# A change to a kernel

A Trainium2 kernel in raw Bass. Each change is traced through the code before it is run; then its result is given, and at the end why.

## The inputs

From the reference program:

~~~python
kernel_name = 'mk_gnn_resnorm_d1_gnn_r8_fc685f'
_drawn_inputs = setup_inputs
def setup_inputs(seed: int=0):
    np.random.seed(seed)
    _w = jnp.asarray
    def _rec_inputs():
        import jax
        import jax.numpy as jnp
        _gk = jax.random.key(seed)
        x = -8.776e-05 + 1 * jax.random.normal(jax.random.fold_in(_gk, 1), (6250, 512), jnp.float32)
        src = jax.random.randint(jax.random.fold_in(_gk, 2), (100000,), 0, 6250, jnp.int32)
        dst = jax.random.randint(jax.random.fold_in(_gk, 3), (100000,), 0, 6250, jnp.int32)
        _o = jnp.argsort(dst, stable=True)
        src = src[_o]
        dst = dst[_o]
        return (x, src, dst)
    x, src, dst = _rec_inputs()
    def _L0_gnn_setup():
        import jax, jax.numpy as jnp
        import numpy as np
        N_NODES = 1250
        N_EDGES = 20000
        D_IN = 512
        D_HID = 1024
        key = jax.random.key(seed)
        ks = jax.random.split(key, 8)
        feat = jax.random.normal(ks[0], (N_NODES, D_IN), dtype=jnp.float32)
        W1 = jax.random.normal(ks[1], (D_IN, D_HID), dtype=jnp.float32) * (1.0 / np.sqrt(D_IN))
        b1 = jnp.zeros((D_HID,), dtype=jnp.float32)
        W2 = jax.random.normal(ks[2], (D_HID, D_IN), dtype=jnp.float32) * (1.0 / np.sqrt(D_HID))
        b2 = jnp.zeros((D_IN,), dtype=jnp.float32)
        eps = jnp.zeros((1,), dtype=jnp.float32)
        src = jax.random.randint(ks[3], (N_EDGES,), 0, N_NODES, dtype=jnp.int32)
        dst = jax.random.randint(ks[4], (N_EDGES,), 0, N_NODES, dtype=jnp.int32)
        return {'feat': feat, 'W1': W1, 'b1': b1, 'W2': W2, 'b2': b2, 'eps': eps, 'src': src, 'dst': dst}
    _L0_gnn_all = _L0_gnn_setup()
    _L0_gnn_in = {k: v for k, v in _L0_gnn_all.items() if k in ('W1', 'b1', 'W2', 'b2', 'eps')}
    del _L0_gnn_all
    return {'x': x, 'src': src, 'dst': dst, 'L0_gnn_W1': _L0_gnn_in['W1'], 'L0_gnn_b1': _L0_gnn_in['b1'], 'L0_gnn_W2': _L0_gnn_in['W2'], 'L0_gnn_b2': _L0_gnn_in['b2'], 'L0_gnn_eps': _L0_gnn_in['eps']}
def setup_inputs(seed=0):
    import zlib
    import numpy as np
    out = dict(_drawn_inputs(seed))
    spreads = {'L0_gnn_b1': (0.0, 0.392), 'L0_gnn_b2': (0.0, 0.27)}
    factors = {}
    for name, (base, spread) in spreads.items():
        noise = np.random.default_rng([zlib.crc32(name.encode()), seed]).standard_normal(out[name].shape)
        drawn = base * np.exp(spread * noise) if base else spread * noise
        out[name] = jnp.asarray(drawn.astype(out[name].dtype))
    for name, factor in factors.items():
        out[name] = (out[name] * factor).astype(out[name].dtype)
    return out
~~~

## The kernel

This version passes the check below. Parts that the changes do not touch are left out, as marked.

~~~python
from contextlib import ExitStack
import concourse.bass as bass
from concourse import mybir
F32 = mybir.dt.float32
F32R = mybir.dt.float32r
I32 = mybir.dt.int32
ALU = mybir.AluOpType
ACT = mybir.ActivationFunctionType
AX = mybir.AxisListType
P = 128
N = 6250
E = 100000
D = 512
HID = 1024
TN = 125
TILES = N // TN
GROUPS = TILES // 2
SLOTS = 16
WIN = SLOTS * P
AHEAD = 3
TC = D // P
HC = HID // P
# ... lines 23 to 25 left out
ROW = 160
RP = 125
BLK = E // (ROW * RP)
GT = 125
# ... lines 30 to 35 left out
QN = 32
QUARTERS = 4
# ... lines 38 to 42 left out
PLACES = AT[3] + LAST[3] - FIRST[3] + 1
BOUNDS = TILES * QUARTERS
BHALF = BOUNDS // 2
FRONT = -1
BACK = SLOTS
HALF = TILES // 2
SHARED = 4
MARGIN = 16
SCAN = MARGIN + HALF + 1
BATCHES = ((0, 3, 7, 11), (4, 8, 12, 13), (1, 5, 9, 14), (2, 6, 10, 15))
# ... lines 53 to 56 left out
NB = len(BATCHES)
STEPS = 2 * NB
assert sorted(k for b in BATCHES for k in b) == list(range(SLOTS))
assert (sorted(qk for b in SUMS for qk in b if qk[1] not in (FRONT, BACK))
        == [(q, k) for q in range(QUARTERS) for k in range(FIRST[q], LAST[q] + 1)])
L1_SHARE = (0, 24, 34, 34, 4, 0, 0, 0)
L2_SHARE = (0, 0, 0, 0, 6, 12, 17, 13)
assert sum(L1_SHARE) == L1_PRODUCTS and sum(L2_SHARE) == L2_PRODUCTS
# ... lines 65 to 74 stand in the diff
    neigh = nc.dram_tensor("neigh", (N, D), F32, kind="Internal").ap()
    one_pair = nc.dram_tensor("one_pair", (TILES + AHEAD, 2 * WIN), I32, kind="Internal").ap()
    pairs = nc.dram_tensor("pairs", (E + WIN, 2), I32, kind="Internal").ap()
    with ExitStack() as ctx:
# ... lines 79 to 82 left out
        def sem(name):
            return ctx.enter_context(nc.semaphore(name))
# ... lines 85 to 87 left out
        shared = sb("shared", [P, SHARED, D], F32)
        onehot = sb("onehot", [P, 2, PLACES, QN], F32)
        onehot_shared = sb("onehot_shared", [P, 4, 2, QN], F32)
        place_shared = sb("place_shared", [P, TILES + AHEAD, 2], F32)
        edge_shared = sb("edge_shared", [P, SHARED], I32)
        pair_shared = sb("pair_shared", [P, SHARED, 2], I32)
        dst_shared = sb("dst_shared", [P, SHARED], F32)
# ... lines 95 to 103 left out
        b1c = sb("b1c", [P, HC], F32)
        onepe = sb("onepe", [P, 2], F32)
# ... lines 106 to 108 left out
        iota_col = sb("iota_col", [P, 1], F32)
        first_node = sb("first_node", [P, TILES + AHEAD], F32)
        all_ones = sb("all_ones", [P, P], F32)
        ones = all_ones[:, 0:1]
        beyond = sb("beyond", [SLOTS, P, 2], I32)
        win = sb("win", [P, 4, 2 * P], I32)
# ... lines 115 to 126 left out
        verdict = sb("verdict", [P, 8], F32)
        flag = sb("flag", [1, 1], I32)
        gone = sb("gone", [1, 1], F32)
        rooms = (late[:, 0, :], late[:, 1, :], rst[:, :, :].rearrange("p i d -> p (i d)"))
        wstage = [rooms[ROOM[q]] for q in range(WPIECES)]
        xroom = xt[0:RP, :, :].rearrange("p s d -> p (s d)")
# ... lines 133 to 149 stand in the diff
        firstf = spare[0:1, 208:208 + TILES]
        scan = [spare[0:1, at:at + SHARED * SCAN].rearrange(by_chunk, h=2, s=2) for at in (260, 430)]
        origin = spare[0:1, 600:600 + SHARED * (HALF + 1)].rearrange(by_chunk, h=2, s=2)
        shift_at = spare[0:1, 704:704 + SHARED * (HALF + 2)].rearrange(by_chunk, h=2, s=2)
        jump = spare[0:1, 812:812 + SHARED * (HALF + 1)]
        passed, jumped = (shared[:, 0, i * P:i * P + SHARED * (HALF + 1)] for i in range(2))
# ... lines 156 to 162 left out
        s_const = sem("s_const")
        s_small = sem("s_small")
        s_b2 = sem("s_b2")
        s_dst = sem("s_dst")
        s_src = sem("s_src")
        s_pairs = sem("s_pairs")
        s_beyond = sem("s_beyond")
        s_pad = sem("s_pad")
        s_prep = sem("s_prep")
# ... lines 172 to 174 left out
        s_bound = sem("s_bound")
        s_start = sem("s_start")
        s_over = sem("s_over")
        s_over_pe = sem("s_over_pe")
        s_edge_shared = sem("s_edge_shared")
        s_pair_shared = sem("s_pair_shared")
        s_dst_shared = sem("s_dst_shared")
        s_place_shared = sem("s_place_shared")
        s_hot_shared = sem("s_hot_shared")
# ... lines 184 to 189 stand in the diff
        s_wlo = sem("s_wlo")
        s_win = [sem(f"s_win{i}") for i in range(4)]
        s_winf = sem("s_winf")
        s_go = sem("s_go")
        s_winT = sem("s_winT")
        s_idx = sem("s_idx")
        s_place = sem("s_place")
        s_onehot = sem("s_onehot")
        s_gather = [[sem(f"s_gather{i}_{b}") for b in range(NB)] for i in range(2)]
        s_seg = sem("s_seg")
# ... lines 200 to 232 left out
        g_again = sem("g_again")
        block = ctx.enter_context(nc.Block())
        def wait_apart(eng, signal, value):
            value = value if type(value) is int else eng.to_reg(value)
            eng.wait_ge(s_flag, 1)
            eng.wait_ge(signal, value)
# ... lines 239 to 252 left out
        @block.sync
        def _(sp):
# ... lines 255 to 260 stand in the diff
                             ).then_inc(s_dst, 16)
                sp.dma_start(dsti[0:RP - 1, BLK - 1, :],
                             bass.AP(dst.tensor, dst.offset + (BLK - 1) * ROW * RP, [[ROW, RP - 1], [1, ROW + 1]])
                             ).then_inc(s_dst, 16)
                last_row = dst[E - ROW:E].rearrange("(a j) -> a j", a=1)
# ... lines 266 to 274 stand in the diff
                else:
                    j = 2 * (q - TC)
# ... lines 277 to 288 stand in the diff
            sp.wait_ge(s_rowdst, 32)
            load_weights(2)
            def in_two(move, tile_rows, room, signal):
                for r0, r1 in ((0, 112), (112, TN)):
                    move(tile_rows, room, r0, r1, signal)
            def load_rows(t, room, r0, r1, signal):
                sp.dma_start(room[r0:r1, :], x[bass.ds(t * TN + r0, r1 - r0), :]).then_inc(signal, 16)
            def store_rows(t, room, r0, r1, signal):
                sp.dma_start(out[bass.ds(t * TN + r0, r1 - r0), :], room[r0:r1, :]).then_inc(signal, 16)
            def load_x(t, slot):
                in_two(load_rows, t, xt[:, slot, :], s_x[slot])
            def main(window_of):
                def load_window(t, slot):
                    sp.dma_start(win[0:SLOTS, slot, :], window_of(t)).then_inc(s_win[slot], 16)
                def load_rest():
                    for steps, load, which in BESIDE:
                        sp.wait_ge(s_seg, steps)
# ... lines 306 to 310 left out
                    sp.dma_start(b2b[:, :], b2.partition_broadcast(P)).then_inc(s_b2, 16)
# ... lines 312 to 314 left out
                def group(g, res, lap):
                    T0 = 2 * g
                    for i in range(2):
                        if not (type(g) is int and g == 0 and i == 0):
                            sp.wait_ge(s_winf, T0 + i)
# ... lines 320 to 338 left out
                    sp.wait_ge(s_norm, F + 1)
                    store(F, F % 2)
# ... lines 341 to 356 stand in the diff
                with nc.allow_non_contiguous_dma(reason="an edge a partition"):
                    with sp.Fori(0, GTILES) as t:
                        sp.wait_ge(g_step, t + 1)
                        sp.dma_start(rowidx[0:GT, 0:1], src[bass.ds(t * GT, GT)].rearrange("(p a) -> p a", a=1)
# ... lines 361 to 364 left out
                sp.wait_ge(s_winf, 2)
                for t in range(2):
                    sp.dma_start(win[0:SLOTS, t, :], window_of_nodes(t)).then_inc(g_win, 16)
# ... lines 368 to 371 left out
        def _(pool):
# ... lines 373 to 382 left out
            def gather(table, i, k, slot, signal):
                pool.indirect_dma_start(
                    out=raw[:, i, k, :], out_offset=None, in_=table[:, :],
                    in_offset=bass.IndirectOffsetOnAxis(ap=idx[:, slot, k:k + 1], axis=0)).then_inc(signal, 16)
            pool.wait_ge(s_idx, 1)
            done = 0
            for b in range(NB):
                for k in BATCHES[b]:
                    if done == ROWS_AFTER:
                        pool.wait_ge(s_prep, PREP_ROWIDX)
                        for h in range(2):
                            pool.indirect_dma_start(
                                out=rowdst[0:BHALF, h, :], out_offset=None, in_=dst.rearrange("(r j) -> r j", j=ROW),
                                in_offset=bass.IndirectOffsetOnAxis(ap=rowidx[0:BHALF, h:h + 1], axis=0)
# ... lines 397 to 438 stand in the diff
                pool.wait_ge(g_pool, 2)
                for q in range(QUARTERS):
                    n = min(QN, TN - q * QN)
                    for s in range(2):
                        pool.iota(node_pair[:, q * QSPAN:q * QSPAN + n, s], [[1, n]], base=q * QN,
                                  channel_multiplier=TN).then_inc(g_pool, 1)
                pool.wait_ge(g_pool, 2 + 2 * QUARTERS)
                pool.dma_start(one_pair[0:TILES, :], node).then_inc(g_table, 16)
                pool.memset(zeros, 0.0).then_inc(g_pool, 1)
                pool.wait_ge(g_pool, 3 + 2 * QUARTERS)
                pool.dma_start(one_pair[TILES:TILES + AHEAD, :], zeros[0:AHEAD, :].bitcast(I32)).then_inc(g_zero, 16)
                with pool.Fori(0, TILES) as t:
                    pool.dma_start(neigh[bass.ds(t * TN, TN), :], zeros[0:TN, 0:D]).then_inc(g_zero, 16)
                pool.wait_ge(g_table, 16)
                pool.wait_ge(g_zero, 16 * (TILES + 1))
                pool.memset(before[0:1, 0:1], 0.0).then_inc(g_step, 1)
                with pool.Fori(0, GTILES) as t:
                    wait_apart(pool, g_edge, 32 * t + 32)
                    pool.indirect_dma_start(
                        out=raw[0:GT, 0, 0, :], out_offset=None, in_=x[:, :],
                        in_offset=bass.IndirectOffsetOnAxis(ap=rowidx[0:GT, 0:1], axis=0)).then_inc(g_got, 16)
                    pool.indirect_dma_start(
                        out=raw[0:GT, 0, 1, :], out_offset=None, in_=neigh[:, :],
                        in_offset=bass.IndirectOffsetOnAxis(ap=rowdst[0:GT, 0, 0:1], axis=0)).then_inc(g_got, 16)
                    wait_apart(pool, g_dve, 7 * t + 8)
                    pool.indirect_dma_start(
                        out=neigh[:, :], out_offset=bass.IndirectOffsetOnAxis(ap=rowdst[0:GT, 0, 1:2], axis=0),
                        in_=raw[0:GT, 0, 2, :], in_offset=None, bounds_check=N - 1,
                        oob_is_err=False).then_inc(g_put, 16)
                    wait_apart(pool, g_put, 16 * t + 16)
# ... lines 469 to 476 stand in the diff
        @block.scalar
        def _(act):
            def cut_weights(q):
                act.wait_ge(s_wload[q], 16)
                act.activation(weights(q)[0], wstage[q], ACT.Copy).then_inc(s_whi, 1)
# ... lines 482 to 487 left out
            def relu_pair(m, jp, first):
                act.wait_ge(s_mm1, HC * m + 2 * jp + 2)
                for jj in range(2):
# ... lines 491 to 495 left out
                    act.activation(hfull[:, jp % 2, jj, :], hp[jp % 2][:, jj, :], ACT.Relu,
                                   bias=b1c[:, j:j + 1]).then_inc(s_relu, 1)
# ... lines 498 to 502 left out
            def root(F, f):
                act.wait_ge(s_mv, F + 1)
                act.activation(std[0:TN, f:f + 1], meanvar[0:TN, f, 1:2], ACT.Sqrt,
                               bias=epsln[0:TN, 0:1]).then_inc(s_std, 1)
            def normalise(F, f):
                act.wait_ge(s_shift, F + 1)
                act.activation(z[0:TN, f, :], z[0:TN, f, :], ACT.Identity, bias=shift[0:TN, f:f + 1],
# ... lines 510 to 518 stand in the diff
                               ACT.Copy).then_inc(s_winf, 1)
            def group(g, res, lap):
                T0 = 2 * g
                static = type(g) is int
# ... lines 523 to 541 left out
                if static and g == 0:
                    for q in (4, 5):
                        cut_weights(q)
                rst_hi(T0, 0, half, g - 1, static and g < 2)
                if not (static and g < 1):
# ... lines 547 to 556 stand in the diff
            pair = run_groups(group)
            with act.Fori(1, GROUPS // 2) as it:
                pair(it)
# ... lines 560 to 569 left out
        def _(dve):
            count = [0]
            def link(ins):
                count[0] += 1
                ins.then_inc(s_prep, 1)
                dve.wait_ge(s_prep, count[0])
            dve.memset(all_ones[:, :], 1.0).then_inc(s_const, 1)
            dve.memset(epsln[:, :], LN_EPS).then_inc(s_const, 1)
            dve.memset(start[:, :], 0).then_inc(s_start0, 1)
            dve.memset(boundf, float(E)).then_inc(s_const, 1)
# ... lines 580 to 584 left out
            def cut_weights(q):
                dve.wait_ge(s_whi, q + 1)
                hi, lo = weights(q)
                dve.tensor_tensor(lo, wstage[q], hi.bitcast(F32), ALU.subtract).then_inc(s_wlo, 1)
            def window_tables(T, slot):
                dve.wait_ge(s_winT, T + 1)
                dve.tensor_copy(idx[:, slot, :], tables[:, 0:SLOTS]).then_inc(s_idx, 1)
                dve.tensor_scalar(place[:, slot, :], tables[:, SLOTS:2 * SLOTS],
                                  first_node[:, bass.ds(T, 1)], None, ALU.subtract).then_inc(s_place, 1)
# ... lines 594 to 600 left out
            def one_hots(T, i, slot, first=False):
                dve.wait_ge(s_place, T + 1)
                if not first:
                    dve.wait_ge(s_seg, NB * (T - 1))
                for q in range(QUARTERS):
                    one_hot(i, slot, q, s_onehot)
            def one_hots_shared(T, slot):
                dve.wait_ge(s_place_shared, SHARED)
# ... lines 609 to 613 left out
            window_tables(0, 0)
            dve.memset(beyond[:, :, 0], 0).then_inc(s_beyond, 1)
            dve.memset(beyond[:, :, 1], -1000000).then_inc(s_beyond, 1)
            dve.memset(spare[0:1, 260:600], 0.0).then_inc(s_const, 1)
# ... lines 618 to 632 stand in the diff
            dve.wait_ge(s_prep_pe, 1)
            link(dve.tensor_scalar(rowidx[0:BHALF, :], tables[0:BHALF, 302:304], float(BLK * RP - 1), None,
                                   ALU.min))
# ... lines 636 to 641 stand in the diff
            link(dve.tensor_reduce(verdict[0:RP, 0:1], falls, AX.X, ALU.max))
            link(dve.tensor_scalar(verdict[0:RP, 1:2], verdict[0:RP, 0:1], 0.0, None, ALU.is_gt))
            for q in range(2):
                cut_weights(q)
# ... lines 646 to 655 left out
            dve.wait_ge(s_const, 1)
            dve.tensor_copy(boundf[:, 0:BOUNDS], tables[0:1, 0:BOUNDS]).then_inc(s_bound, 1)
            dve.tensor_copy(verdict[0:1, 1:2], tables[0:1, BOUNDS:BOUNDS + 1]).then_inc(s_bound, 1)
            dve.wait_ge(s_bound, 2)
            def bound_of(first, n, step=QUARTERS):
# ... lines 661 to 671 stand in the diff
                                                    [boundf.ap[0], (QUARTERS, TILES), (1, QUARTERS + 1)]),
                                   firstf.unsqueeze(2).to_broadcast(shape), ALU.subtract))
            link(dve.tensor_tensor(away, away, middle, ALU.subtract))
            link(dve.tensor_reduce(verdict[0:1, 2:3], away_of[:, :, 1:QUARTERS], AX.XY, ALU.max))
            link(dve.tensor_reduce(verdict[0:1, 3:4], away_of[:, :, 1:QUARTERS], AX.XY, ALU.min))
            of_half = "p (h t) -> p h t"
            dve.wait_ge(s_const, CONSTS - 1)
# ... lines 679 to 685 left out
            link(dve.tensor_scalar(verdict[0:1, 4:5], verdict[0:1, 2:3], float(SLACK), verdict[0:1, 1:2],
                                   ALU.is_gt, ALU.add))
            link(dve.tensor_scalar(verdict[0:1, 5:6], verdict[0:1, 3:4], float(-SLACK), verdict[0:1, 4:5],
                                   ALU.is_lt, ALU.add))
# ... lines 690 to 696 stand in the diff
                dve.wait_ge(g_step, 1)
                dve.tensor_scalar(lower, iota_row[0:GT, 0:GT], iota_col[0:GT, 0:1], None,
                                  ALU.is_lt).then_inc(g_dve, 1)
                with dve.Fori(0, GTILES) as t:
                    dve.wait_ge(g_edge, 32 * t + 32)
                    dve.wait_ge(g_dve, 7 * t + 1)
                    dve.tensor_copy(boundary[0:GT, 0:1], rowdst[0:GT, 0, 0:1]).then_inc(g_dve, 1)
# ... lines 704 to 710 left out
                    dve.tensor_tensor(earlier, same, lower, ALU.mult).then_inc(g_dve, 1)
                    dve.wait_ge(g_dve, 7 * t + 5)
                    dve.tensor_reduce(boundary[0:GT, 1:2], earlier, AX.X, ALU.add).then_inc(g_dve, 1)
                    dve.wait_ge(g_dve, 7 * t + 6)
                    dve.scalar_tensor_tensor(out=rowdst[0:GT, 0, 1:2], in0=boundary[0:GT, 1:2], scalar=FAR,
                                             in1=boundary[0:GT, 0:1], op0=ALU.mult,
                                             op1=ALU.add).then_inc(g_dve, 1)
# ... lines 718 to 720 left out
                    dve.tensor_tensor(raw[0:GT, 0, 2, :], acc[1][0:GT, :], raw[0:GT, 0, 1, :],
                                      ALU.add).then_inc(g_dve, 1)
                dve.memset(far[:, :], -100.0 * FAR).then_inc(g_tab, 1)
                dve.wait_ge(g_win, 32)
                dve.wait_ge(s_place, 2)
                for t in range(2):
                    dve.tensor_copy(winf[0:SLOTS, :, :],
                                    win[0:SLOTS, t, :].rearrange("k (p s) -> k s p", s=2)).then_inc(g_winf, 1)
                    dve.wait_ge(g_winT, t + 1)
                    dve.tensor_copy(idx[:, t, :], tables[:, 0:SLOTS]).then_inc(g_tab, 1)
                    dve.tensor_scalar(place[:, t, :], tables[:, SLOTS:2 * SLOTS], first_node[:, t:t + 1], None,
                                      ALU.subtract).then_inc(g_tab, 1)
                dve.wait_ge(g_tab, 5)
# ... lines 734 to 756 stand in the diff
                else:
                    dve.wait_ge(s_seg, NB * (T + 1))
                dve.wait_ge(s_x[slot], 32 * lap + 32)
                if type(T) is int and T == 0:
# ... lines 761 to 763 left out
                dve.scalar_tensor_tensor(out=rst[0:TN, i, :], in0=xt[0:TN, slot, :], scalar=onepe[0:TN, 1:2],
                                         in1=acc[i][0:TN, :], op0=ALU.mult, op1=ALU.add).then_inc(s_rst, 1)
            def rst_lo(T, i, half):
                dve.wait_ge(s_rhi, T + 1)
                cols = slice(i * TN, (i + 1) * TN)
                dve.tensor_tensor(rstT[1][:, half, :, cols], turned[:, :, 0:TN],
                                  rstT[0][:, half, :, cols].bitcast(F32), ALU.subtract).then_inc(s_rlo, 1)
            def h_lo(m, jp):
                dve.wait_ge(s_hhi, PAIRS * m + jp + 1)
                dve.tensor_tensor(hT[1][:, 2 * jp:2 * jp + 2, :], hfull[:, jp % 2, :, :],
                                  hT[0][:, 2 * jp:2 * jp + 2, :].bitcast(F32), ALU.subtract).then_inc(s_hlo, 1)
            def double_x(F, slot):
# ... lines 776 to 778 left out
                dve.scalar_tensor_tensor(out=xt[0:TN, slot, :], in0=xt[0:TN, slot, :], scalar=2.0,
                                         in1=b2b[0:TN, :], op0=ALU.mult, op1=ALU.add).then_inc(s_double, 1)
            def residuals(F, f, slot, stores):
# ... lines 782 to 785 left out
                dve.tensor_tensor(z[0:TN, f, :], xt[0:TN, slot, :], y[f][0:TN, :], ALU.add).then_inc(s_z, 1)
            def take_moments(F, f):
                dve.wait_ge(s_z, F + 1)
                dve.bn_stats(moments[0:TN, f, :], z[0:TN, f, :]).then_inc(s_mom, 1)
                wait_apart(dve, s_mom, F + 1)
                dve.bn_aggr(meanvar[0:TN, f, :], moments[0:TN, f, :]).then_inc(s_mv, 1)
            def scale_shift(F, f):
                dve.wait_ge(s_std, F + 1)
                dve.reciprocal(rstd[0:TN, f:f + 1], std[0:TN, f:f + 1]).then_inc(s_rstd, 1)
                dve.wait_ge(s_rstd, F + 1)
# ... lines 796 to 809 stand in the diff
                dve.tensor_scalar(dst_shared[:, :], pair_shared[:, :, 1], far[:, 0:1], None,
                                  ALU.add).then_inc(s_dst_shared, 1)
                dve.wait_ge(s_dst_shared, 1)
                for c in range(SHARED):
                    tiles = slice(0, HALF) if c < 2 else slice(HALF, TILES + AHEAD)
                    dve.tensor_scalar(place_shared[:, tiles, c % 2], first_node[:, tiles], dst_shared[:, c:c + 1], -1.0,
                                      ALU.subtract, ALU.mult).then_inc(s_place_shared, 1)
            def group(g, res, lap):
                T0 = 2 * g
                static = type(g) is int
                half = 0 if res == 0 else 1
                if not (static and g < 1):
# ... lines 822 to 828 stand in the diff
                    one_hots_shared(T0 + 1, (res + 1) % 4)
                if not (static and g < 2):
# ... lines 831 to 867 left out
            dve.wait_ge(s_small, 32)
            dve.tensor_scalar(onepe[:, 1:2], onepe[:, 0:1], 1.0, None, ALU.add).then_inc(s_const, 1)
            dve.wait_ge(s_const, CONSTS)
# ... lines 871 to 885 left out
                scale_shift(F, F % 2)
        @block.tensor
        def _(pe):
            def window_T(T, first=False):
                if first:
                    pe.wait_ge(s_winf, 1)
                else:
                    wait_apart(pe, s_place, T)
                    wait_apart(pe, s_winf, T + 1)
                for s in range(2):
                    mm = pe.transpose(tables[:, s * SLOTS:(s + 1) * SLOTS], winf[0:SLOTS, s, :],
                                      ident[0:SLOTS, 0:SLOTS])
# ... lines 898 to 903 stand in the diff
                          start=True, stop=True)
            pe.wait_ge(s_prep, PREP_BELOW)
            for h in range(2):
                for b in range(BLK):
# ... lines 908 to 921 stand in the diff
                with pe.Fori(0, GTILES) as t:
                    pe.wait_ge(g_dve, 7 * t + 3)
                    pe.matmul(acc[0][0:GT, 0:GT], copies, ident[0:GT, 0:GT],
# ... lines 925 to 980 left out
            def add(i, slot, half, q, k, pairs_of_tile):
# ... lines 982 to 989 left out
            def sums(i, b, slot, half):
                for q, k in SUMS[b]:
                    mm = add(i, slot, half, q, k, order)
                mm.then_inc(s_seg, 1)
            late_order = [qk for qk in order if qk[1] not in (FRONT, BACK)] + [(0, FRONT), (3, BACK)]
            def sums_before_shared(i, b):
# ... lines 996 to 998 left out
                mm.then_inc(s_seg, 1)
# ... lines 1000 to 1004 left out
            def first_group():
                for p in range(STEPS):
                    i, b = p // NB, p % NB
                    if b == 0:
                        pe.wait_ge(s_onehot, QUARTERS * (i + 1))
                    pe.wait_ge(s_gather[i][b], 16 * len(BATCHES[b]))
                    sums_before_shared(i, b)
                    if p == 2:
# ... lines 1013 to 1025 stand in the diff
                rst_T(0, 0, True)
            def group(g, res, lap, halves):
                T0 = 2 * g
                static = type(g) is int
                half = 0 if res == 0 else 1
                one = layer1(g - 1, 1 - half, static and g < 2)
                two = layer2(g - 1, static and g < 2)
                for p in range(STEPS):
                    i, b = p // NB, p % NB
                    T = T0 + i
                    if b == 0:
                        pe.wait_ge(s_onehot, QUARTERS * (T + 1))
                        pe.wait_ge(s_hot_shared, T + 1)
                        pe.wait_ge(s_rst, T - 1)
                        if halves[i] == 1:
                            pe.wait_ge(s_shared[1], 32)
                    pe.wait_ge(s_gather[i][b], 16 * len(BATCHES[b]) * (g + 1))
# ... lines 1043 to 1082 left out
~~~

## The check

Each version is built for the chip and then run in the instruction-level simulator with its race detector on. The run must end, and the outputs must be finite and agree with the reference within bounds. A version can fail by a data race, a semaphore race, a deadlock, NaN or inf, wrong values, a read of memory that it has not written, or a refusal by the build. The simulator fills memory that was never written with NaN and refuses most reads of bytes that still belong to an earlier tile. The race detector takes semaphore waits and drains, with what follows from them, as order. Queue order serves between TensorE's matmuls and transposes, except in the row-tile case below; on another engine it does not order a compute instruction's write after an earlier compute instruction's read, whatever the distance. It also counts as data races, when nothing orders them, two engines on one PSUM bank and 32-partition quadrant, reads included; two matmuls from different row tiles of one tiling mode into one bank and quadrant; and two Pool instructions in which different Q7 cores both read or both write the same 16 partitions, the cores being counted from each operand's start partition. A wait on an engine's compute instruction covers its earlier compute instructions. Most reads of SBUF or PSUM bytes last written under another tensor's name are refused, padding included.

## Change 1, to the kernel above

~~~diff
--- before.py
+++ after.py
@@ -65,10 +65,12 @@
 BESIDE = ((1, "w", 4), (1, "x", 0), (3, "w", 5), (4, "x", 1), (4, "w", 6), (5, "w", 7),
           (6, "x", 2), (7, "x", 3))
 ROWS_AFTER = 7
+EARLY = 36
 PAIRS_AFTER = 2
 PREP_BELOW = 2
 PREP_ROWIDX = PREP_BELOW + 1
-PREP_BOUNDARY = PREP_ROWIDX + 2 + 3 + 4
+PREP_TABLES = PREP_ROWIDX + 2
+PREP_BOUNDARY = PREP_TABLES + 3 + 4
 CONSTS = 10
 SHARED_ROWS = 9
 def build(nc, x, src, dst, W1, b1, W2, b2, eps, out):
@@ -133,17 +135,22 @@
         dsti = xroom[:, 0:BLK * (ROW + 1)].bitcast(I32).rearrange("p (b j) -> p b j", b=BLK)
         falls = xroom[:, 2 * D:2 * D + BLK * ROW]
         before = raw[:, :, :, :].rearrange("p i s d -> p (i s d)")
-        below = before[:, 18 * D:18 * D + BLK * BOUNDS].rearrange("p (b n) -> p b n", b=BLK)
-        rowcmp = before[:, 20 * D:20 * D + 2 * ROW].rearrange("p (h j) -> p h j", h=2)
-        srci = before[0:RP, 21 * D:21 * D + BLK * ROW].bitcast(I32).rearrange("p (b j) -> p b j", b=BLK)
-        both = before[0:RP, 23 * D:23 * D + 2 * BLK * ROW].bitcast(I32)
-        beside = both.rearrange("p (b j s) -> p b j s", b=BLK, s=2)
-        bound_node = before[:, 27 * D:27 * D + BOUNDS]
-        rowdst = before[:, 28 * D:28 * D + 2 * ROW].bitcast(I32).rearrange("p (h j) -> p h j", h=2)
-        middle = before[0:1, 29 * D:29 * D + TILES * (QUARTERS + 1)]
-        away = before[0:1, 30 * D:30 * D + TILES * (QUARTERS + 1)]
         node = before[0:TILES, 4 * D:4 * D + 2 * WIN].bitcast(I32)
         zeros = before[:, 12 * D:12 * D + 2 * WIN]
+        other = before[:, SLOTS * D:2 * SLOTS * D]
+        below = other[:, 7 * D:7 * D + BLK * BOUNDS].rearrange("p (b n) -> p b n", b=BLK)
+        rowcmp = other[:, 11 * D:11 * D + 2 * ROW].rearrange("p (h j) -> p h j", h=2)
+        bound_node = other[:, 12 * D:12 * D + BOUNDS]
+        rowdst = other[:, 13 * D:13 * D + 2 * ROW].bitcast(I32).rearrange("p (h j) -> p h j", h=2)
+        srci = other[0:RP, 3 * D:3 * D + BLK * ROW].bitcast(I32).rearrange("p (b j) -> p b j", b=BLK)
+        parts = ((0, 3, 5 * D), (3, BLK, 9 * D))
+        both = [other[0:RP, at:at + 2 * (c1 - c0) * ROW].bitcast(I32) for c0, c1, at in parts]
+        hot_room = onehot[0:1, 1, :, :].rearrange("p k n -> p (k n)")
+        away = hot_room[:, 0:TILES * (QUARTERS + 1)]
+        middle = hot_room[:, 256:256 + TILES * (QUARTERS + 1)]
+        early = shared[:, 1, 0:EARLY].bitcast(I32)
+        under = shared[:, 1, 64:64 + 2 * EARLY].rearrange("p (t j) -> p t j", t=2)
+        tally = shared[:, 1, 160:162]
         spare = shared[:, 2:4, :].rearrange("p c d -> p (c d)")
         by_chunk = "p (h s t) -> p h s t"
         boundf = spare[0:1, 0:BOUNDS + 4]
@@ -184,6 +191,11 @@
         s_shared = [sem(f"s_shared{h}") for h in range(2)]
         s_whole = sem("s_whole")
         s_first_win = sem("s_first_win")
+        s_second_win = sem("s_second_win")
+        s_early = sem("s_early")
+        s_tally = sem("s_tally")
+        s_tally_pe = sem("s_tally_pe")
+        s_second = sem("s_second")
         s_flag = sem("s_flag")
         s_wload = [sem(f"s_wload{q}") for q in range(WPIECES)]
         s_whi = sem("s_whi")
@@ -255,6 +267,7 @@
             for s, edges in enumerate((src, dst)):
                 sp.dma_start(win[0:SLOTS, 0, s * P:(s + 1) * P],
                              edges[0:WIN].rearrange("(k p) -> k p", p=P)).then_inc(s_first_win, 16)
+            sp.dma_start(early, dst[0:P * EARLY].rearrange("(p j) -> p j", j=EARLY)).then_inc(s_early, 16)
             with nc.allow_non_contiguous_dma(reason="rows of dst, each with the first element of the next"):
                 sp.dma_start(dsti[:, 0:BLK - 1, :],
                              bass.AP(dst.tensor, dst.offset, [[ROW, RP], [ROW * RP, BLK - 1], [1, ROW + 1]])
@@ -266,9 +279,6 @@
                 sp.dma_start(dsti[RP - 1:RP, BLK - 1, 0:ROW], last_row).then_inc(s_dst, 16)
                 sp.dma_start(dsti[RP - 1:RP, BLK - 1, ROW:ROW + 1], last_row[:, ROW - 1:ROW]).then_inc(s_dst, 16)
             sp.dma_start(srci, src.rearrange("(b q j) -> q b j", b=BLK, q=RP)).then_inc(s_src, 16)
-            sp.dma_start(onepe[:, 0:1], eps.partition_broadcast(P)).then_inc(s_small, 16)
-            with nc.allow_non_contiguous_dma(reason="the bias of the hidden layer, one a partition"):
-                sp.dma_start(b1c[:, :], b1.rearrange("(c p) -> p c", p=P)).then_inc(s_small, 16)
             def load_weights(q):
                 if q < TC:
                     sp.dma_start(wstage[q], W1[q * P:(q + 1) * P, :]).then_inc(s_wload[q], 16)
@@ -277,12 +287,21 @@
                     sp.dma_start(wstage[q].rearrange("p (c n) -> p c n", c=2),
                                  W2[j * P:(j + 2) * P, :].rearrange("(c p) n -> p c n", p=P)
                                  ).then_inc(s_wload[q], 16)
+            sp.wait_ge(s_second, 1)
+            second = sp.value_load(start[0:1, 1:2], min_val=0, max_val=E - WIN)
+            for s, edges in enumerate((src, dst)):
+                sp.dma_start(win[0:SLOTS, 1, s * P:(s + 1) * P],
+                             edges[bass.ds(second, WIN)].rearrange("(k p) -> k p", p=P)).then_inc(s_second_win, 16)
             sp.wait_ge(s_dst, 64)
             for q in range(2):
                 load_weights(q)
-            sp.wait_ge(s_pairs, 2)
-            sp.dma_start(pairs[0:E, :].rearrange("(b q j) s -> q b (j s)", b=BLK, q=RP),
-                         both.rearrange("p (b c) -> p b c", b=BLK)).then_inc(s_pad, 16)
+            sp.dma_start(onepe[:, 0:1], eps.partition_broadcast(P)).then_inc(s_small, 16)
+            with nc.allow_non_contiguous_dma(reason="the bias of the hidden layer, one a partition"):
+                sp.dma_start(b1c[:, :], b1.rearrange("(c p) -> p c", p=P)).then_inc(s_small, 16)
+            sp.wait_ge(s_pairs, 4)
+            by_row = pairs[0:E, :].rearrange("(b q j) s -> q b (j s)", b=BLK, q=RP)
+            for (c0, c1, _), room in zip(parts, both):
+                sp.dma_start(by_row[:, c0:c1, :], room.rearrange("p (b c) -> p b c", b=c1 - c0)).then_inc(s_pad, 16)
             sp.wait_ge(s_beyond, 2)
             sp.dma_start(pairs[E:E + WIN, :].rearrange("(k p) s -> k (p s)", p=P),
                          beyond[:, :, :].rearrange("k p s -> k (p s)")).then_inc(s_pad, 16)
@@ -341,16 +360,15 @@
                 for f in range(2):
                     sp.wait_ge(s_store[f], 32 * TILES // 2)
                 for slot in range(4):
-                    n = len(range(slot if slot else 4, TILES + AHEAD, 4))
+                    n = len(range(slot if slot > 1 else slot + 4, TILES + AHEAD, 4))
                     sp.wait_ge(s_win[slot], 16 * n)
             def window_of_edges(t):
                 at = sp.value_load(start[0:1, bass.ds(t, 1)], min_val=0, max_val=E)
                 return pairs[bass.ds(at, WIN), :].rearrange("(k p) s -> k (p s)", p=P)
             def window_of_nodes(t):
                 return one_pair[bass.ds(t, 1), :].rearrange("a (k c) -> (a k) c", c=2 * P)
-            sp.wait_ge(s_pad, 32)
+            sp.wait_ge(s_pad, 48)
             sp.wait_ge(s_start, 1)
-            sp.dma_start(win[0:SLOTS, 1, :], window_of_edges(1)).then_inc(s_win[1], 16)
             sp.wait_ge(s_flag, 1)
             general = sp.value_load(flag[0:1, 0:1], min_val=0, max_val=1)
             with sp.If(general > 0):
@@ -397,42 +415,47 @@
                                 ).then_inc(s_rowdst, 16)
                     gather(x, 0, k, 0, s_gather[0][b])
                     done += 1
+            pool.wait_ge(s_idx, 2)
+            pool.wait_ge(s_prep, PREP_BOUNDARY)
+            pool.wait_ge(s_pairs, 4)
+            for b in range(NB):
+                if b == PAIRS_AFTER:
+                    pool.wait_ge(s_pad, 48)
+                    pool.wait_ge(s_edge_shared, 1)
+                    for c in range(SHARED):
+                        pool.indirect_dma_start(
+                            out=pair_shared[:, c, :], out_offset=None, in_=pairs[:, :],
+                            in_offset=bass.IndirectOffsetOnAxis(ap=edge_shared[:, c:c + 1], axis=0)
+                            ).then_inc(s_pair_shared, 16)
+                for k in BATCHES[b]:
+                    gather(x, 1, k, 1, s_gather[1][b])
             def main(table):
                 def group(g, res, lap):
                     T0 = 2 * g
                     for i in range(2):
                         T = T0 + i
-                        if type(T) is int and T == 0:
+                        if type(T) is int and T < 2:
                             continue
                         wait_apart(pool, s_idx, T + 1)
-                        if not (type(T) is int and T < 2):
-                            wait_apart(pool, s_seg, NB * (T - 1))
+                        wait_apart(pool, s_seg, NB * (T - 1))
                         for b in range(NB):
-                            if type(T) is int and T == 1 and b == PAIRS_AFTER:
-                                pool.wait_ge(s_edge_shared, 1)
-                                for c in range(SHARED):
-                                    pool.indirect_dma_start(
-                                        out=pair_shared[:, c, :], out_offset=None, in_=pairs[:, :],
-                                        in_offset=bass.IndirectOffsetOnAxis(ap=edge_shared[:, c:c + 1], axis=0)
-                                        ).then_inc(s_pair_shared, 16)
                             for k in BATCHES[b]:
                                 gather(table, i, k, (res + i) % 4, s_gather[i][b])
-                        if type(T) is int and T == 1:
-                            pool.wait_ge(s_pair_shared, 16 * SHARED)
-                            for c in range(SHARED):
-                                pool.indirect_dma_start(
-                                    out=shared[:, c, :], out_offset=None, in_=table[:, :],
-                                    in_offset=bass.IndirectOffsetOnAxis(ap=pair_shared[:, c, 0:1], axis=0)
-                                    ).then_inc(s_shared[c // 2], 16)
+                pool.wait_ge(s_pair_shared, 16 * SHARED)
+                for c in range(SHARED):
+                    pool.indirect_dma_start(
+                        out=shared[:, c, :], out_offset=None, in_=table[:, :],
+                        in_offset=bass.IndirectOffsetOnAxis(ap=pair_shared[:, c, 0:1], axis=0)
+                        ).then_inc(s_shared[c // 2], 16)
                 pair = run_groups(group)
                 with pool.Fori(1, GROUPS // 2) as it:
                     pair(it)
-            pool.wait_ge(s_pad, 32)
             pool.wait_ge(s_flag, 1)
             general = pool.value_load(flag[0:1, 0:1], min_val=0, max_val=1)
             with pool.If(general > 0):
-                for b in range(NB):
-                    pool.wait_ge(s_gather[0][b], 16 * len(BATCHES[b]))
+                for i in range(2):
+                    for b in range(NB):
+                        pool.wait_ge(s_gather[i][b], 16 * len(BATCHES[b]))
                 node_pair = node.rearrange("t (e s) -> t e s", s=2)
                 pool.memset(node_pair[:, :, 0], 0).then_inc(g_pool, 1)
                 pool.memset(node_pair[:, :, 1], -1000000).then_inc(g_pool, 1)
@@ -469,8 +492,9 @@
                     pool.memset(before[0:1, 0:1], 0.0).then_inc(g_step, 1)
                 pool.wait_ge(g_step, GTILES + 1)
                 pool.wait_ge(g_tab, 5)
-                for k in range(SLOTS):
-                    gather(neigh, 0, k, 0, g_again)
+                for i in range(2):
+                    for k in range(SLOTS):
+                        gather(neigh, i, k, i, g_again)
                 main(neigh)
             with pool.Else():
                 main(x)
@@ -510,9 +534,10 @@
                                scale=rstd[0:TN, f:f + 1]).then_inc(s_norm, 1)
             def window_f32(T, slot, lap, first=False):
                 if first:
-                    act.wait_ge(s_first_win, 32)
+                    act.wait_ge((s_first_win, s_second_win)[T], 32)
                 else:
-                    act.wait_ge(s_win[slot], 16 * lap + (16 if slot else 0))
+                    act.wait_ge(s_win[slot], 16 * lap + (16 if slot > 1 else 0))
+                if not (type(T) is int and T == 0):
                     act.wait_ge(s_winT, T)
                 planes = "k (s p) -> k s p" if first else "k (p s) -> k s p"
                 act.activation(winf[0:SLOTS, :, :], win[0:SLOTS, slot, :].rearrange(planes, s=2),
@@ -547,10 +572,9 @@
                     root(T0 - 2, 0)
                     normalise(T0 - 2, 0)
             window_f32(0, 0, 0, True)
-            for q in range(2):
+            window_f32(1, 1, 0, True)
+            for q in range(3):
                 cut_weights(q)
-            window_f32(1, 1, 0)
-            cut_weights(2)
             act.wait_ge(s_small, 32)
             act.wait_ge(s_const, CONSTS)
             act.wait_ge(s_go, 1)
@@ -618,15 +642,25 @@
             dve.memset(spare[0:1, 600:704], float(E)).then_inc(s_const, 1)
             dve.memset(spare[0:1, 704:812], 0.0).then_inc(s_const, 1)
             dve.memset(far[:, :], 0.0).then_inc(s_const, 1)
+            dve.wait_ge(s_early, 16)
+            for t in range(2):
+                dve.tensor_scalar(under[:, t, :], early, float((t + 1) * TN), None, ALU.is_lt).then_inc(s_tally, 1)
+            dve.wait_ge(s_tally, 2)
+            dve.tensor_reduce(tally, under, AX.X, ALU.add).then_inc(s_tally, 1)
+            dve.wait_ge(s_tally_pe, 1)
+            dve.tensor_copy(verdict[0:1, 4:6], y[0][0:1, 0:2]).then_inc(s_tally, 1)
+            dve.wait_ge(s_const, 5)
+            dve.wait_ge(s_tally, 4)
+            dve.scalar_tensor_tensor(out=verdict[0:1, 6:7], in0=verdict[0:1, 4:5], scalar=-float(WIN),
+                                     in1=verdict[0:1, 5:6], op0=ALU.add, op1=ALU.add).then_inc(s_tally, 1)
+            dve.wait_ge(s_tally, 5)
+            dve.tensor_scalar(start[0:1, 1:2], verdict[0:1, 6:7], 0.5, 0.0, ALU.mult, ALU.max).then_inc(s_second, 1)
             dve.wait_ge(s_dst, 64)
             link(dve.tensor_copy(lastf[0:RP, :], dsti[:, :, ROW - 1]))
             shape = [RP, BLK, BOUNDS]
             link(dve.tensor_tensor(below[0:RP, :, :], bound_node[0:RP, :].unsqueeze(1).to_broadcast(shape),
                                    lastf[0:RP, :].unsqueeze(2).to_broadcast(shape), ALU.is_gt))
             assert count[0] == PREP_BELOW
-            dve.wait_ge(s_src, 16)
-            dve.tensor_copy(beside[:, :, :, 0], srci).then_inc(s_pairs, 1)
-            dve.tensor_copy(beside[:, :, :, 1], dsti[:, :, 0:ROW]).then_inc(s_pairs, 1)
             dve.wait_ge(s_place, 1)
             for q in range(2):
                 one_hot(0, 0, q, s_onehot)
@@ -636,6 +670,14 @@
             assert count[0] == PREP_ROWIDX
             link(dve.tensor_copy(boundary[0:BHALF, 0:2], rowidx[0:BHALF, :]))
             link(dve.tensor_copy(boundary[0:BHALF, 2:4], tables[0:BHALF, 300:302]))
+            assert count[0] == PREP_TABLES
+            window_tables(1, 1)
+            for s, edges in ((1, dsti[:, :, 0:ROW]), (0, srci)):
+                if s == 0:
+                    dve.wait_ge(s_src, 16)
+                for (c0, c1, _), room in zip(parts, both):
+                    beside = room.rearrange("p (b j s) -> p b j s", b=c1 - c0, s=2)
+                    dve.tensor_copy(beside[:, :, :, s], edges[:, c0:c1, :]).then_inc(s_pairs, 1)
             for q in range(2, QUARTERS):
                 one_hot(0, 0, q, s_onehot)
             link(dve.tensor_tensor(falls.rearrange("p (b j) -> p b j", b=BLK), dsti[:, :, 0:ROW], dsti[:, :, 1:ROW + 1], ALU.subtract))
@@ -661,11 +703,12 @@
                 return bass.AP(boundf.tensor, boundf.offset + first, [boundf.ap[0], (step, n)])
             rel = "p (t q) -> p t q"
             away_of = away.rearrange(rel, q=QUARTERS + 1)
-            link(dve.scalar_tensor_tensor(out=firstf[:, 1:TILES], in0=bound_of(QUARTERS, TILES - 1), scalar=-float(WIN),
-                                          in1=bound_of(2 * QUARTERS, TILES - 1), op0=ALU.add, op1=ALU.add))
-            dve.tensor_scalar(start[0:1, 1:TILES], firstf[:, 1:TILES], 0.5, 0.0, ALU.mult,
+            link(dve.scalar_tensor_tensor(out=firstf[:, 2:TILES], in0=bound_of(2 * QUARTERS, TILES - 2), scalar=-float(WIN),
+                                          in1=bound_of(3 * QUARTERS, TILES - 2), op0=ALU.add, op1=ALU.add))
+            dve.tensor_scalar(start[0:1, 2:TILES], firstf[:, 2:TILES], 0.5, 0.0, ALU.mult,
                               ALU.max).then_inc(s_start, 1)
             dve.wait_ge(s_start, 1)
+            dve.wait_ge(s_second, 1)
             link(dve.tensor_copy(firstf, start[0:1, 0:TILES]))
             shape = [1, TILES, QUARTERS + 1]
             link(dve.tensor_tensor(away_of, bass.AP(boundf.tensor, boundf.offset,
@@ -690,7 +733,30 @@
             link(dve.tensor_scalar(verdict[0:1, 6:7], verdict[0:1, 0:1], float(P), verdict[0:1, 5:6],
                                    ALU.is_gt, ALU.add))
             dve.tensor_scalar(flag[:, :], verdict[0:1, 6:7], 0.5, None, ALU.is_gt).then_inc(s_flag, 1)
-            window_tables(1, 1)
+            steps = [0]
+            def over(ins):
+                steps[0] += 1
+                ins.then_inc(s_over, 1)
+                dve.wait_ge(s_over, steps[0])
+            over(dve.tensor_copy(origin[:, :, 0, 0:HALF], bound_of(0, TILES).rearrange(of_half, h=2)))
+            over(dve.tensor_scalar(origin[:, :, 1, 0:HALF], firstf.rearrange(of_half, h=2), float(WIN), None, ALU.add))
+            for n, by in enumerate((1, 2, 4, 8, 16)):
+                a, b = scan[n % 2], scan[1 - n % 2]
+                over(dve.tensor_tensor(b[:, :, :, MARGIN:SCAN], a[:, :, :, MARGIN:SCAN],
+                                       a[:, :, :, MARGIN - by:SCAN - by], ALU.add))
+            over(dve.tensor_tensor(shift_at[:, :, :, 1:HALF + 2], origin, scan[1][:, :, :, MARGIN:SCAN], ALU.subtract))
+            over(dve.tensor_tensor(jump.rearrange(by_chunk, h=2, s=2), shift_at[:, :, :, 1:HALF + 2],
+                                   shift_at[:, :, :, 0:HALF + 1], ALU.subtract))
+            assert steps[0] == SHARED_ROWS
+            def find_shared_edges():
+                count = SHARED * (HALF + 1)
+                dve.wait_ge(s_over_pe, 1)
+                over(dve.tensor_scalar(passed, y[0][:, 0:count], iota_col[:, 0:1], None, ALU.is_le))
+                over(dve.tensor_tensor(jumped, passed, y[1][:, 0:count], ALU.mult))
+                over(dve.tensor_reduce(dst_shared[:, :], jumped.rearrange("p (c t) -> p c t", c=SHARED), AX.X, ALU.add))
+                dve.tensor_scalar(edge_shared[:, :], dst_shared[:, :], iota_col[:, 0:1], None,
+                                  ALU.add).then_inc(s_edge_shared, 1)
+            find_shared_edges()
             dve.wait_ge(s_flag, 1)
             general = dve.value_load(flag[0:1, 0:1], min_val=0, max_val=1)
             with dve.If(general > 0):
@@ -734,23 +800,8 @@
                 for q in range(QUARTERS):
                     one_hot(0, 0, q, g_onehot)
                 dve.wait_ge(g_onehot, QUARTERS)
-                dve.wait_ge(g_again, 16 * SLOTS)
+                dve.wait_ge(g_again, 2 * 16 * SLOTS)
             dve.memset(gone[0:1, 0:1], 0.0).then_inc(s_go, 1)
-            steps = [0]
-            def over(ins):
-                steps[0] += 1
-                ins.then_inc(s_over, 1)
-                dve.wait_ge(s_over, steps[0])
-            over(dve.tensor_copy(origin[:, :, 0, 0:HALF], bound_of(0, TILES).rearrange(of_half, h=2)))
-            over(dve.tensor_scalar(origin[:, :, 1, 0:HALF], firstf.rearrange(of_half, h=2), float(WIN), None, ALU.add))
-            for n, by in enumerate((1, 2, 4, 8, 16)):
-                a, b = scan[n % 2], scan[1 - n % 2]
-                over(dve.tensor_tensor(b[:, :, :, MARGIN:SCAN], a[:, :, :, MARGIN:SCAN],
-                                       a[:, :, :, MARGIN - by:SCAN - by], ALU.add))
-            over(dve.tensor_tensor(shift_at[:, :, :, 1:HALF + 2], origin, scan[1][:, :, :, MARGIN:SCAN], ALU.subtract))
-            over(dve.tensor_tensor(jump.rearrange(by_chunk, h=2, s=2), shift_at[:, :, :, 1:HALF + 2],
-                                   shift_at[:, :, :, 0:HALF + 1], ALU.subtract))
-            assert steps[0] == SHARED_ROWS
             def make_rst(T, i, slot, lap, first):
                 if type(T) is int and T < 2:
                     dve.wait_ge(s_whole, T + 1)
@@ -796,14 +847,6 @@
                 dve.scalar_tensor_tensor(out=shift[0:TN, f:f + 1], in0=meanvar[0:TN, f, 0:1], scalar=-1.0,
                                          in1=rstd[0:TN, f:f + 1], op0=ALU.mult,
                                          op1=ALU.mult).then_inc(s_shift, 1)
-            def find_shared_edges():
-                count = SHARED * (HALF + 1)
-                dve.wait_ge(s_over_pe, 1)
-                over(dve.tensor_scalar(passed, y[0][:, 0:count], iota_col[:, 0:1], None, ALU.is_le))
-                over(dve.tensor_tensor(jumped, passed, y[1][:, 0:count], ALU.mult))
-                over(dve.tensor_reduce(dst_shared[:, :], jumped.rearrange("p (c t) -> p c t", c=SHARED), AX.X, ALU.add))
-                dve.tensor_scalar(edge_shared[:, :], dst_shared[:, :], iota_col[:, 0:1], None,
-                                  ALU.add).then_inc(s_edge_shared, 1)
             def place_shared_edges():
                 dve.wait_ge(s_edge_shared, 1)
                 dve.wait_ge(s_pair_shared, 16 * SHARED)
@@ -822,7 +865,6 @@
                     make_rst(T0 - 1, 1, (res + 3) % 4, lap + (res - 1) // 4, static and g < 2)
                 one_hots(T0 + 1, 1, (res + 1) % 4, static and g < 1)
                 if static and g == 0:
-                    find_shared_edges()
                     for q in (2, 3):
                         cut_weights(q)
                 else:
@@ -898,6 +940,8 @@
                 mm.then_inc(s_winT, 1)
             pe.wait_ge(s_const, 5)
             window_T(0, True)
+            pe.wait_ge(s_tally, 3)
+            pe.matmul(y[0][0:1, 0:2], ones, tally, start=True, stop=True).then_inc(s_tally_pe, 1)
             pe.wait_ge(s_place, 1)
             for h in range(2):
                 pe.matmul(tables[0:BHALF, 300 + h:301 + h], bound_node[0:1, h * BHALF:(h + 1) * BHALF], ones[0:1, :],
@@ -908,14 +952,19 @@
                     mm = pe.matmul(tables[0:BHALF, 302 + h:303 + h], below[0:RP, b, h * BHALF:(h + 1) * BHALF],
                                    ones[0:RP, :], start=(b == 0), stop=(b == BLK - 1))
             mm.then_inc(s_prep_pe, 1)
+            pe.wait_ge(s_prep, PREP_TABLES)
+            window_T(1)
+            pe.wait_ge(s_place, 2)
             pe.wait_ge(s_prep, PREP_BOUNDARY)
             for h in range(2):
                 pe.matmul(tables[0:1, h * BHALF:(h + 1) * BHALF], boundary[0:BHALF, 6 + h:7 + h],
                           ident[0:BHALF, 0:BHALF], start=True, stop=True)
             pe.matmul(tables[0:1, BOUNDS:BOUNDS + 1], verdict[0:RP, 1:2], ones[0:RP, :],
                       start=True, stop=True).then_inc(s_prep_pe, 1)
-            pe.wait_ge(s_bound, 2)
-            window_T(1)
+            pe.wait_ge(s_over, SHARED_ROWS)
+            count = SHARED * (HALF + 1)
+            pe.matmul(y[0][:, 0:count], all_ones[0:1, :], scan[1][:, :, :, MARGIN:SCAN], start=True, stop=True)
+            pe.matmul(y[1][:, 0:count], all_ones[0:1, :], jump, start=True, stop=True).then_inc(s_over_pe, 1)
             pe.wait_ge(s_flag, 1)
             general = pe.value_load(flag[0:1, 0:1], min_val=0, max_val=1)
             with pe.If(general > 0):
@@ -1013,13 +1062,6 @@
                         window_T(2)
                     elif p == 3:
                         window_T(3)
-                    elif p == 1:
-                        pe.wait_ge(s_over, SHARED_ROWS)
-                        count = SHARED * (HALF + 1)
-                        pe.matmul(y[0][:, 0:count], all_ones[0:1, :], scan[1][:, :, :, MARGIN:SCAN],
-                                  start=True, stop=True)
-                        pe.matmul(y[1][:, 0:count], all_ones[0:1, :], jump,
-                                  start=True, stop=True).then_inc(s_over_pe, 1)
                 pe.wait_ge(s_shared[0], 32)
                 for T in range(2):
                     sums_of_shared(T)
~~~

### Trace

1. The diff in order.
 - Constants: `EARLY = 36`, and `PREP_TABLES` = 5, so `PREP_BOUNDARY` stays 12.
 - Staging views move to `other`, the i=1 half of `raw`. `away` and `middle` move into `onehot[0:1, 1]`, and `early`, `under`, `tally` are placed in `shared[:, 1]`.
 - Five semaphores are added: `s_second_win`, `s_early`, `s_tally`, `s_tally_pe`, `s_second`.
 - SP loads `early`, then window 1 straight from src and dst at a start read from `start[0:1, 1:2]`. `s_pairs` goes to 4 and `s_pad` to 48.
 - Pool issues tile 1's gathers and the pair gathers before the flag; the shared gathers go first in `main`.
 - ACT runs `window_f32(1, 1, 0, True)` directly after window 0.
 - DVE gains the tally, `window_tables(1, 1)` moves up, and the scan and `find_shared_edges` precede the flag branch.
 - PE gains the tally matmul, an early `window_T(1)`, and the scan matmuls before the branch.

2. Layout of `other`, base 16D, in units of D=512. BLK = 100000/(160·125) = 5 and BOUNDS = 200.
 - `srci`: 3D plus 800, ending at 4.56D. `both[0]`: 5D plus 2·3·160=960, ending at 6.875D.
 - `below`: 7D plus 1000, ending at 8.95D. `both[1]`: 9D plus 640, ending at 10.25D.
 - `rowcmp`: 11D plus 320. `bound_node`: 12D plus 200. `rowdst`: 13D plus 320.
 No pair overlaps. `node` covers 4D to 12D of `before`, and `zeros` covers 12D to 20D, which reaches `other` slots 0 to 3 and so `srci`. All of these are one tensor's bytes, so no cross-name read arises.

3. Do tile 1's gathers overwrite staging too soon? `raw[:, 1, k, :]` for k 0..15 covers all of `other`. The batches in order are (0,3,7,11), (4,8,12,13), (1,5,9,14), (2,6,10,15).
 - Batch 0 hits slot 3 (`srci`), 7 (`below`) and 11 (`rowcmp`). `srci` is read by the pair copies, and `s_pairs` 4 closes it. `below` is read by the PE matmuls; those precede `s_prep_pe` 1, which DVE awaits before later links, and `s_prep` 12 follows it.
 - Slot 8 is `below`'s tail, closed the same way. Slots 12 and 13 are `bound_node` and `rowdst`. `bound_node` is read by DVE for `below` and by PE before `s_prep_pe`. `rowdst` is used for `rowcmp` and a boundary column; the seven links after PREP_TABLES include those, and the last writes columns 6:8.
 - Slots 5, 6, 9, 10 are the `both` rooms. Batch 2 is index PAIRS_AFTER, where Pool waits `s_pad` 48: three DMAs of 16, all complete.
 The order of batches therefore fits the rooms.

4. PREP count. After `PREP_TABLES` = 5 come falls, the verdict reduce and is_gt (3), then four links in the left-out lines, making 12. That matches the +3+4. The pair copies, `window_tables` and one-hots use other semaphores, so the count holds.

5. The second start. `early` holds dst[0:4608], 36 a partition. `under[t]` is 1 where dst < 125(t+1). Tile 1's edges end near 4000, with a deviation of about 62, so 4608 covers them. `tally` [P,2] is summed over partitions by `ones` into `y[0][0:1, 0:2]`: out is [1,2], lhsT is [128,1]. The count of nodes below 125 equals bound 4, and below 250 equals bound 8. The old formula for start[1] was firstf[1] = bound[4] − WIN + bound[8], times 0.5, max 0. The new one is the same: about (2000−2048+4000)/2 = 1976. A half value is converted to int32 by the same rule in both versions. In a badly skewed input the truncated count would give a different start, but `firstf` is copied from `start`, so the verdict sees the actual one.

6. Does `start[0:1, 2:TILES]` have matching indices? `firstf[:, 2:]` uses bound_of(8, 48) and bound_of(12, 48): tile t needs 4t and 4(t+1), so t=2 gives 8 and 12. The last is 12+47·4 = 200, the `boundf` element filled with E. `start` is zeroed by `s_start0`; its wait lies in left-out lines or not. The DVE writer of `start[0:1,1:2]` follows a memset on the same engine, and the wait on `s_const` ≥ 5, with later same-engine increments, covers earlier DVE instructions as the check counts it. `s_const` may also have increments from Pool, but `s_tally` 4 is itself on DVE instructions after the memset, which closes it.

7. Deadlock: tally chain. PE: `s_const` 5, `window_T(0, True)` on `s_winf` 1, then `s_tally` 3, matmul. DVE: `window_tables(0,0)` waits `s_winT` 1, then memsets, `s_early`, tally, `s_tally_pe`. SP waits `s_second` after all first loads; no load that DVE needs beforehand was moved behind it. `s_early` is issued before. The order is acyclic.

8. ACT window 1: waits `s_second_win` 32 and `s_winT` 1, then writes `winf` and increments `s_winf` to 2. PE `window_T(1)` waits `s_place` 1, `s_winf` 2 through `wait_apart`. Here `wait_apart` begins with `eng.wait_ge(s_flag, 1)`. Question: does PE now wait for the flag before the flag can be computed? `window_T(1)` has `first=False`, so the else branch runs: `wait_apart(pe, s_place, T)` issues `eng.wait_ge(s_flag, 1)` first. The flag is set by DVE at `dve.tensor_scalar(flag...).then_inc(s_flag, 1)`, the sole printed increment, after `window_tables(1, 1)`, whose first line is `dve.wait_ge(s_winT, T + 1)` = 2. `s_winT` 2 comes from PE's `window_T(1)` transpose. PE awaits the flag, DVE awaits PE.

9. Can the printed `wait_apart` escape this? The definition is unconditional: an int `value` skips only `to_reg`, and the `s_flag` wait follows for any engine and value. The visible `window_T` has no special case for T = 1; only `first` bypasses it, and the call is `window_T(1)`. Lines 239 to 252 come after the function's last printed wait and cannot remove it. In the version before, the call sat after `pe.wait_ge(s_bound, 2)`, and DVE ran `window_tables(1, 1)` directly after the flag's `tensor_scalar`, so the flag did not depend on the transpose. Now it does, twice over: PE's boundary matmuls into `tables` (`s_prep_pe` 2), from which `boundf` and the verdict are taken, also stand behind `window_T(1)` on PE's queue. By contrast Pool's new line is a plain `pool.wait_ge(s_idx, 2)` and ACT's are plain waits, so those would not block by themselves.

10. Values at the stop. `s_flag` = 0, PE held at the first wait of `window_T(1)`; `s_winT` = 1, DVE held at 2 with `s_prep` = 5; `s_idx` = 1, Pool held at 2; `s_pairs` = 0, SP held at 4 after the weight and bias loads; ACT, past its two window copies and the early weight cuts, held at `s_go` (or earlier at `s_const`). No other printed line increments `s_flag`.

11. Remaining places, briefly. `away` in `onehot[0:1, 1]` takes 250 columns and `middle` 256 to 506, ahead of tile 1's one-hots. The scan matmuls write `y[0]` and `y[1]` before the branch, with counts 4·26 = 104. SP's window drain starts at slot 5 for slot 1, since tile 1's window has left `s_win[1]`, and ACT's matching offset is 0 for slots 0 and 1. None of this but the writing of `middle` is reached by the run.

12. Is a fault met sooner? Before the stop come the `early` load, the tally and window 1. `tally` is written by the reduce before PE reads it, on `s_tally` 3. `y[0]` is read by DVE after `s_tally_pe`. The order in step 7 closes these, and the operands are ordinary fp32 or int32. The cycle in step 8 holds on every schedule, so the forecast is a hang: PE on `s_flag`, DVE on `s_winT`.

Verdict before the run: it deadlocks (chance of passing: 4 in 100).

### Result

The version deadlocked.

~~~text
DeadlockException: Deadlock detected!
simulate(): machine quiescent with 17 timeline(s) still parked — deadlock:
  core 0 I-2035: parked on SemWait { wait: SyncWait { sync_type: semaphore, id: 134, ant_name: Some("s_wload2"), wait_mode: sem_ge_imm, wait_value: Some(16), wait_reg: None }, receive_overhead_ns: 8 }
  core 0 I-2430: parked on SemWait { wait: SyncWait { sync_type: semaphore, id: 148, ant_name: Some("s_winT"), wait_mode: sem_ge_imm, wait_value: Some(2), wait_reg: None }, receive_overhead_ns: 7 }
  core 0 I-3150: parked on SemWait { wait: SyncWait { sync_type: semaphore, id: 131, ant_name: Some("s_flag"), wait_mode: sem_ge_imm, wait_value: Some(1), wait_reg: None }, receive_overhead_ns: 12 }
[cut]
~~~

## Trying a fix

Steps 8 and 9 found this: DVE's wait for `s_winT` 2 and a wait for `s_flag` 1, likely PE's, are both parked in the cut message. ACT's `s_wload2` wait is downstream, since SP stands at `s_pairs`; step 10 misplaced ACT. Window 1's transpose needs flag-free waits.

~~~diff
--- before.py
+++ after.py
@@ -931,5 +931,5 @@
             def window_T(T, first=False):
                 if first:
-                    pe.wait_ge(s_winf, 1)
+                    pe.wait_ge(s_winf, T + 1)
                 else:
                     wait_apart(pe, s_place, T)
@@ -954,5 +954,5 @@
             mm.then_inc(s_prep_pe, 1)
             pe.wait_ge(s_prep, PREP_TABLES)
-            window_T(1)
+            window_T(1, True)
             pe.wait_ge(s_place, 2)
             pe.wait_ge(s_prep, PREP_BOUNDARY)
~~~

PE now waits plainly for `s_winf` 2; its earlier `s_place` 1 and `s_prep` 5 waits already protect `tables`, and ACT's third window copy waits for `s_winT` 2. That frees DVE, then `s_idx`, `s_pairs`, SP's weight load and the flag. Window 0 still waits for 1. The risk is a race hidden in left-out lines by the first long run past this point: early gathers over staging, or the `s_const` 5 wait. The printed orders make a pass likelier. Chance of passing: 76 in 100.

The patched version passed the check.

By the printed code the parked `s_flag` wait is PE's: ACT stands at `s_wload2`, DVE at `s_winT`, SP at `s_pairs` and Pool at `s_idx`. The pass confirms that a plain wait on PE breaks the cycle and that the feared races did not show on the simulator; it was not run on a chip. The patch cures the fault, gives up no part of the change and adds no order beyond window 1's own `s_winf` 2. The two hunks were run only together, so neither is proven alone. The later printed calls, `window_T(2)` and `window_T(3)`, follow PE's flag wait and need no mending.

## Why change 1 failed

The rule that decides is the code's own: `wait_apart` waits for the flag whatever signal it is given, so nothing that the flag depends on may stand behind a call of it. Before the change DVE set the flag ahead of `window_tables(1, 1)`, and PE issued the boundary matmuls ahead of `window_T(1)`; the two together kept the same wait harmless. A chip would hang too: the Trainium skill's page Debugging Trainium Hangs names unsatisfiable semaphore waits as a cause.

The trace in hindsight. The forecast of a hang was right. Step 8 decided it, by the real cause, and step 9 closed the escape. Step 10 is false about ACT alone: it puts ACT "past its two window copies and the early weight cuts, held at `s_go` (or earlier at `s_const`)". ACT was held at the third cut of its `for q in range(3)`, for which SP's `load_weights(2)` had not been issued. Two words also slip: what step 5 calls a "count of nodes" is a count of edges by destination node, and the "slot 5" of step 11 is tile 5, the first that `s_win[1]` still counts. Step 3 on the `rowdst` reads and step 4 on the last four links rested on left-out lines. The pass of the patched version showed no fault in the staging layout, tally or moved gathers on the simulator.

To carry over. When a helper call is moved ahead of a signal's producer, open the helper and list every wait inside it, such as a flag wait hidden in `wait_apart`, then check whether the producer now depends on the helper's own result or on anything queued behind the call on its engine, as the boundary matmuls were here.
